# A change to a kernel

A Trainium2 kernel in raw Bass. Each change is traced through the code before it is run; then its result is given, and at the end why.

## The inputs

The reference program's inputs, by name, type and shape:

~~~text
x: float32 [50000, 128]
src: int32 [25000]
dst: int32 [25000]
edge_attr_128: float32 [25000, 128]
edge_type_1001: int32 [25000]
edge_weight: float32 [25000]
L0_gnn_W_self: float32 [2, 128, 128]
L0_gnn_b_self: float32 [2, 128]
L0_gnn_W_neigh: float32 [2, 128, 128]
L0_gnn_b_neigh: float32 [2, 128]
L0_gnn_layer_bias: float32 [2, 128]
L0_gnn_W_agg: float32 [128, 128]
L0_gnn_b_agg: float32 [128]
L1_gnn_W_lin: float32 [128, 128]
L1_gnn_b_lin: float32 [128]
L1_gnn_W_msg: float32 [128, 128]
L1_gnn_b_msg: float32 [128]
L1_gnn_W_upd: float32 [256, 128]
L1_gnn_b_upd: float32 [128]
L2_gnn_W1: float32 [256, 256]
L2_gnn_b1: float32 [256]
L2_gnn_ln_g: float32 [256]
L2_gnn_ln_b: float32 [256]
L2_gnn_W2: float32 [256, 128]
L2_gnn_b2: float32 [128]
L3_gnn_rel_emb: float32 [1001, 128]
L3_gnn_W1: float32 [128, 128]
L3_gnn_W2: float32 [128, 128]
L3_gnn_ln1_g: float32 [128]
L3_gnn_ln1_b: float32 [128]
L3_gnn_ln2_g: float32 [128]
L3_gnn_ln2_b: float32 [128]
~~~

## The kernel

This version passes the check below. Parts that the changes do not touch are left out, as marked.

~~~python
from contextlib import ExitStack
import concourse.bass as bass
from concourse import mybir
F32 = mybir.dt.float32
F16 = mybir.dt.float16
BF16 = mybir.dt.bfloat16
I32 = mybir.dt.int32
U16 = mybir.dt.uint16
ALU = mybir.AluOpType
ACT = mybir.ActivationFunctionType
AX_X = mybir.AxisListType.X
PE_ENGINE = mybir.EngineType.PE
# ... lines 13 to 19 left out
HID = 256
K = 4
ROWS = K * P
GROUPS = -(-N // ROWS)
LAST_NODES = (N - (GROUPS - 1) * ROWS) // K
XROWS = GROUPS * ROWS
# ... lines 26 to 48 left out
def pipeline(engine, n, unroll, stages, tail=1):
    ahead = min(item[1] for item in stages if item)
    stages = [item and (item[0], item[1] - ahead) for item in stages]
    lag_max = max(item[1] for item in stages if item)
    body = 2 * unroll
    first = -(-(lag_max + 4) // body) * body
    end = (n - tail) // body * body
    def step(j, u):
        for item in stages:
            if item is SETTLE:
                engine.drain()
                continue
            stage, lag = item
            slot = (u - lag) % unroll
            q = j + (u - lag - slot) // unroll
            i = q * unroll + slot
            if not isinstance(i, int) or 0 <= i < n:
                stage(i, q, slot)
    for t in range(first):
        step(t // unroll, t % unroll)
    with engine.Fori(first // body, end // body) as j:
        for u in range(body):
            step(2 * j + u // unroll, u % unroll)
    for t in range(end, n + lag_max):
        step(t // unroll, t % unroll)
def later(i, behind):
    return not isinstance(i, int) or i >= behind
def program(nc, t, out):
    ctx = ExitStack()
    with ctx:
# ... lines 79 to 84 left out
        x1_d, xa_d, xc_d, x5_d = (dram(f"nodes_{n}", (XROWS, D)) for n in ("l0", "a", "c", "l3"))
        sum_d = {n: dram(f"sums_{n}", (GROUPS * P, ROWS)) for n in ("l0a", "l0b", "l1", "l2", "l3a", "l3b")}
# ... lines 87 to 242 left out
        sums = node("sums", [P, 8, ROWS])
# ... lines 244 to 248 left out
        sums2 = node("sums2", [P, 4, ROWS])
        loaded_to = node.at
        xT = node("xT", [P, 4, ROWS])
        nT = node("nT", [P, 4, ROWS])
        res = node("res", [P, 4, K, D])
        xout = node("xout", [P, 4, K, D])
# ... lines 255 to 260 left out
        xb = node("xb", [P, 8, K, D])
        xbT = node("xbT", [P, 2, ROWS])
        res_b = node("res_b", [P, 4, K, D])
        hid = node("hid", [P, 4, K, HID])
# ... lines 265 to 318 left out
        WINDOWS = {"l0a": ("dst", SRC, t["x"], "weight"), "l0b": ("dst", SRC, x1_d, "weight"),
                   "l1": ("src", DST, xa_d, "plain"),
                   "l3a": ("dst", SRC, xc_d, "rel"), "l3b": ("dst", SRC, x5_d, "rel")}
# ... lines 322 to 334 left out
        PHASES = ("d0", "d1", "d2", "d3a", "d3b")
        def node_totals(phase):
            front, late_a, late_b = {"d0": (3, 0, 0), "d1": (3, 1, 0), "d2": (4, 1, 0),
                                     "d3a": (2, 1, 0), "d3b": (2, 1, 1)}[phase]
            used = {"d0": "tx xT add iv nT mm below act",
                    "d1": "root0 tx xT add iv nT mm act x2 y res var rstd norm",
                    "d2": "root0 tx xT nT mm res var rstd xb txb xbT hm hc hst root1 hrs hn th hT ob o res2 o2 root2 rstd2 norm",
                    "d3a": "root0 iv nT mm var rstd unit scaled norm act",
                    "d3b": "root0 root2 iv nT mm var rstd unit scaled shifted res2 o2 rstd2 norm"}[phase].split()
# ... lines 344 to 346 left out
            for slot in range(4):
                n = 16 * len(range(slot, GROUPS, 4))
                made[f"ra{slot}"] = late_a * n
# ... lines 350 to 371 left out
        FEEDS = {"d0": "l0a", "d1": "l0b", "d2": "l1", "d3a": "l3a", "d3b": "l3b"}
# ... lines 373 to 426 left out
        def _(sp):
# ... lines 428 to 476 left out
            def nodes(phase, front, front_free, late, ready, dest, lag):
                s = node_s[phase]
                sp.wait_ge(*edge_s[FEEDS[phase]]["step"](BUFFERS[FEEDS[phase]].free_below(loaded_to)))
                def fetch_rows(buf, table):
                    def fetch(i, slot, semaphore):
                        p = LAST_NODES if table.shape[0] == N and isinstance(i, int) and i == GROUPS - 1 else P
                        sp.dma_start(buf[0:p, slot, :, :], table[bass.ds(i * ROWS, p * K), :].rearrange("(p k) d -> p k d", k=K))\
                          .then_inc(semaphore, 16)
                    return fetch
                def fetch_block(buf, table, count):
                    def fetch(i, slot, semaphore):
                        sp.dma_start(buf[0:count, slot, :], table[bass.ds(i * count, count), :]).then_inc(semaphore, 16)
                    return fetch
                def fetch_row_to_all(buf, table):
                    def fetch(i, slot, semaphore):
                        sp.dma_start(buf[:, slot, :], table[bass.ds(i, 1), :].rearrange("a n -> (a n)").partition_broadcast(P))\
                          .then_inc(semaphore, 16)
                    return fetch
                KINDS = {"all": fetch_row_to_all, "rows": fetch_rows, "sums": lambda buf, table: fetch_block(buf, table, P),
                         "inv": lambda buf, table: fetch_block(buf, table, 3), "link": lambda buf, table: fetch_block(buf, table, 3 * K)}
                def load(i, q, slot):
                    if later(i, 8):
                        for f in front_free:
                            held(*s[f](i - 7))
                    if isinstance(i, int) and i < 8:
                        sums_stored(sp, phase, i)
                    elif isinstance(i, int) and i == 8:
                        sums_stored(sp, phase)
                    for kind, buf, table in front:
                        KINDS[kind](buf, table)(i, slot, s[f"in{slot}"].sem)
                def late_load(kind, buf, table, name, free):
                    def stage(i, q, slot):
                        if later(i, 4):
                            held(*s[free](i - 3))
                        KINDS[kind](buf, table)(i, slot % 4, s[f"{name}{slot % 4}"].sem)
                    return stage
                def store(i, q, slot):
                    held(*s[ready](i + 1))
                    p = LAST_NODES if dest is out and isinstance(i, int) and i == GROUPS - 1 else P
                    sp.dma_start(dest[bass.ds(i * ROWS, p * K), :].rearrange("(p k) d -> p k d", k=K),
                                 xout[0:p, slot % 4, :, :]).then_inc(s[f"st{slot % 4}"].sem, 16)
                pipeline(sp, GROUPS, 8, [(load, 0)] + [(late_load(*item[:-1]), item[-1]) for item in late] + [(store, lag)])
                stores_done(sp, phase)
                stage_end(sp)
            edges("l0a", 1)
            nodes("d0", [("rows", xin, t["x"]), ("sums", sums, sum_d["l0a"]), ("inv", inv3, inv_d["l0"])], ["tx", "nT"], [],
                  "act", x1_d, 9)
            edges("l0b", 2)
            nodes("d1", [("rows", xin, x1_d), ("sums", sums, sum_d["l0b"]), ("inv", inv3, inv_d["l0"])], ["tx", "nT"],
# ... lines 526 to 532 stand in the diff
            edges("l3b", 5)
            nodes("d3b", [("sums", sums, sum_d["l3b"]), ("inv", inv3, inv_d["l3"])], ["nT"],
                  [("rows", xin, x5_d, "ra", "mm", 1), ("rows", xres, xc_d, "rb", "shifted", 5)], "norm", out, 13)
        @block.gpsimd
        def _(pool):
            def held(semaphore, value):
                pool.wait_ge(semaphore, value)
                pool.sem_inc(pool_step, 1)
            pool.memset(ident[:, :], 0.0)
            pool.memset(neg_half[:, :], -0.5)
            pool.memset(pos_half[:, :], 0.5)
            pool.memset(below_p[:, :], 0.0)
            pool.memset(upto_p[:, :], 0.0)
            pool.drain().then_inc(s_const, 1)
            pool.wait_ge(s_const, 1)
            pool.affine_select(out=ident[:, :], in_=ident[:, :], compare_op=ALU.not_equal, fill=1.0, base=0,
                               pattern=[[-1, P]], channel_multiplier=1)
            pool.affine_select(out=below_p[:, :], in_=below_p[:, :], compare_op=ALU.is_ge, fill=1.0, base=0,
                               pattern=[[-1, P]], channel_multiplier=1)
            pool.affine_select(out=upto_p[:, :], in_=upto_p[:, :], compare_op=ALU.is_gt, fill=1.0, base=0,
                               pattern=[[-1, P]], channel_multiplier=1)
            pool.iota(node_of[:, :], pattern=[[1, K], [K, P]], base=0, channel_multiplier=0, allow_small_or_imprecise_dtypes=True)
            pool.iota(iota_t[:, :], pattern=[[1, STEPS + 3]], base=0, channel_multiplier=0, allow_small_or_imprecise_dtypes=True)
            pool.iota(iota_p[:, :], pattern=[[P, 2]], base=0, channel_multiplier=1, allow_small_or_imprecise_dtypes=True)
            pool.iota(iota_e[:, :], pattern=[[1, TILES]], base=0, channel_multiplier=TILES, allow_small_or_imprecise_dtypes=True)
            pool.drain().then_inc(s_const, 1)
            def scatter(name, rows):
                n = SORTS.index(name)
                for b in range(BATCHES):
                    if b >= 4:
                        held(s_scat[b % 4], base_of(n, b % 4) + 64 * (b // 4))
                    of = rows(b)
                    for k in range(b * K, b * K + K):
                        pool.indirect_dma_start(out=rec_d[name], out_offset=bass.IndirectOffsetOnAxis(ap=place[name][:, k:k + 1], axis=0),
                                                in_=of(k), in_offset=None)\
                            .then_inc(s_scat[b % 4], 16)
                for b in range(4):
                    held(s_scat[b], base_of(n + 1, b))
                pool.sem_inc(s_scattered, 1)
            def as_placed(b):
                if b % 7 == 0:
                    held(s_place, b // 7 + 1)
                if b % 4 == 3:
# ... lines 576 to 609 left out
                            .then_inc(s[f"got{b % 4}"].sem, 16)
            def add_x(i, q, slot):
                s = node_s["d1"]
                held(*s["xT"](i + 1))
                held(*s[f"in{slot}"](48 * (q + 1)))
                pool.tensor_tensor(sums[:, slot, :], sums[:, slot, :], xT[:, slot % 4, :], ALU.add).then_inc(s["add"].sem, 1)
            def join(i, q, slot):
                s = node_s["d1"]
                held(*s["act"](i + 1))
                if later(i, 2):
                    held(*s["y"](i - 1))
                pool.tensor_tensor(x2T[:, slot % 2, :], above[:, slot % 2, :], below[:, slot % 2, :], ALU.subtract)\
                    .then_inc(s["x2"].sem, 1)
            def scale(phase, layer):
                s = node_s[phase]
                def stage(i, q, slot):
                    held(*s["unit"](i + 1))
                    pool.tensor_tensor(aff[:, slot, :, :], aff[:, slot, :, :],
                                       g3[:, layer:layer + 1, :].to_broadcast([P, K, D]), ALU.mult).then_inc(s["scaled"].sem, 1)
                return stage
            def power(phase, n, ready, done):
                s = node_s[phase]
                def stage(i, q, slot):
                    held(*s[ready](i + 1))
                    at = slot % 4
                    pool.tensor_tensor(rstd[:, n, at, :], vare[:, n, at, :], neg_half[:, :], ALU.pow)\
                        .then_inc(s[f"root{n}"].sem, 1)
                    held(*s[f"root{n}"](i + 1))
                    pool.tensor_tensor(shift[:, n, at, :], negmean[:, n, at, :], rstd[:, n, at, :], ALU.mult)\
                        .then_inc(s[done].sem, 1)
                return stage
            def rel_rows(half):
                b = half // 2
                if half % 2 == 0 and b >= 4:
                    held(rel_put[b % 4], 16 * (b // 4))
                for k in range(2 * (half % 2), 2 * (half % 2) + 2):
                    pool.indirect_dma_start(out=rel_get[:, b % 4, k, :], out_offset=None, in_=rel_d,
                                            in_offset=bass.IndirectOffsetOnAxis(ap=sorted_by["dst"][:, b * K + k, TYPE:TYPE + 1], axis=0))\
                        .then_inc(rel_got[b % 4], 16)
            def rel_store(b):
                held(rel_got[b % 4], 64 * (b // 4 + 1))
                pool.dma_start(rel_edge_d[:, b * K:(b + 1) * K, :], rel_get[:, b % 4, :, :]).then_inc(rel_put[b % 4], 16)
            def d2():
# ... lines 653 to 662 stand in the diff
                    if i % 2 and 4 <= i < GROUPS + 4:
                        rel_store(i // 2 - 2)
                for b in range(4):
                    held(rel_put[b], 16 * len(range(b, BATCHES, 4)))
            def beside(phase, last, work):
                work()
                for name in last:
                    held(*node_s[phase][name](GROUPS))
                pool.sem_inc(s_stage, 1)
            edges("l0a", 1)
            beside("d0", (), lambda: scatter("src", as_turned))
            edges("l0b", 2)
            beside("d1", ("add", "x2", "rstd"), lambda: pipeline(pool, GROUPS, 8, [(add_x, 4), (join, 8), (power("d1", 0, "var", "rstd"), 12)]))
            edges("l1", 3)
            beside("d2", ("hrs", "rstd", "rstd2"), d2)
            edges("l3a", 4)
            beside("d3a", ("scaled", "rstd"), lambda: pipeline(pool, GROUPS, 8, [(scale("d3a", 0), 8), (power("d3a", 0, "var", "rstd"), 6)]))
            edges("l3b", 5)
            beside("d3b", ("scaled", "rstd", "rstd2"), lambda: pipeline(pool, GROUPS, 8, [(scale("d3b", 1), 8), (power("d3b", 0, "var", "rstd"), 6),
                                                      (power("d3b", 2, "o2", "rstd2"), 10)]))
        @block.vector
        def _(dve):
            dve.memset(dst_i[:, :], int(NO_NODE))
            dve.memset(src_i[:, :], int(NO_NODE))
            dve.memset(type_i[:, :], 0)
            dve.memset(weight[:, :], 0.0)
            dve.drain().then_inc(s_cdve, 1)
            dve.memset(bias3[:, :], 0.0)
            dve.memset(bmsg_k[:, :], 0.0)
            dve.memset(brow[:, :, :], 0.0)
            dve.drain().then_inc(s_cdve, 1)
            dve.memset(ones[:, :], 1.0)
            dve.memset(link3[:, :, :], 1.0)
            dve.memset(ahead[:, 0, :], 0.0)
            dve.wait_ge(s_const, 2)
            dve.tensor_copy(ident_bf[:, :], ident[:, :])
            dve.tensor_scalar(pad[:, :], iota_e[:, :], float(E), None, ALU.is_ge)
            dve.drain().then_inc(s_cdve, 1)
            def members(name, nodes):
                dve.tensor_scalar(part_i[:, :], nodes[:, :], 9, None, ALU.arith_shift_right)
                dve.tensor_scalar(key_i[:, :], nodes[:, :], ROWS - 1, None, ALU.bitwise_and)
                dve.drain()
# ... lines 705 to 766 left out
            def lows(name):
                n = SORTS.index(name)
                def some(i):
                    for j in range(28):
                        if not isinstance(i, int) or j >= 4:
# ... lines 772 to 952 left out
            def row_stats(*items, behind=1):
                def rows(n, buf, given):
                    def stage(i, q, slot):
                        for there in given:
                            dve.wait_ge(*there(i + 1))
                        for k in range(K):
                            dve.bn_stats(stat[:, n, k, :], buf[:, slot % buf.shape[1], k, :])
                    return stage
                def halves(n):
                    def stage(i, q, slot):
                        for k in range(K):
                            dve.bn_aggr(mv[:, n, slot % 4, k, :], stat[:, n, k, :])
                    return stage
                def moments(n, done):
                    def stage(i, q, slot):
                        at = slot % 4
                        dve.tensor_scalar(negmean[:, n, at, :], mv[:, n, at, :, 0:1].rearrange("p k a -> p (k a)"), -1.0, None, ALU.mult)
                        dve.tensor_scalar(vare[:, n, at, :], mv[:, n, at, :, 1:2].rearrange("p k a -> p (k a)"), EPS, None, ALU.add)\
                           .then_inc(done.sem, 1)
                    return stage
                return ([SETTLE] + [(rows(n, buf, given), lag) for lag, n, buf, done, *given in items] +
                        [(moments(n, done), lag + 1) for lag, n, buf, done, *given in items if behind] +
                        [SETTLE] + [(halves(n), lag) for lag, n, buf, done, *given in items] +
                        ([] if behind else [SETTLE] + [(moments(n, done), lag) for lag, n, buf, done, *given in items]))
            def loaded(s, q, slot, count):
                dve.wait_ge(*s[f"in{slot}"](16 * count * (q + 1)))
            def loaded_late(s, q, slot):
                dve.wait_ge(*s[f"ra{slot % 4}"](16 * (2 * q + slot // 4 + 1)))
            def rows_of(bank):
                return ps[:, bank, :].rearrange("p (k d) -> p k d", k=K)
            def average(s, bank, ready=None, front=None, banks=2):
                def stage(i, q, slot):
# ... lines 985 to 989 left out
                    if later(i, 4):
                        dve.wait_ge(*s["mm"](i - 3))
                    dve.tensor_tensor(nT[:, slot % 4, :], sums[:, slot, :], ps[:, bank + slot % banks, :], ALU.mult).then_inc(s["nT"].sem, 1)
                return stage
            def d0():
                s = node_s["d0"]
                def add_x(i, q, slot):
                    loaded(s, q, slot, 3)
                    dve.wait_ge(*s["xT"](i + 1))
                    dve.tensor_tensor(sums[:, slot, :], sums[:, slot, :], xT[:, slot % 4, :], ALU.add).then_inc(s["add"].sem, 1)
                def leaky(i, q, slot):
                    dve.wait_ge(*s["below"](i + 1))
                    if later(i, 4):
                        dve.wait_ge(*s[f"st{slot % 4}"](16 * (2 * q + slot // 4)))
                    dve.scalar_tensor_tensor(out=xout[:, slot % 4, :, :].rearrange("p k d -> p (k d)"), in0=ps[:, 4 + slot % 4, :],
                                             scalar=0.0, in1=below[:, slot % 2, :], op0=ALU.max, op1=ALU.subtract).then_inc(s["act"].sem, 1)
                pipeline(dve, GROUPS, 8, [SETTLE, (average(s, 0, "add"), 5), (add_x, 4), (leaky, 8)])
            def d1():
                s = node_s["d1"]
                def residual(i, q, slot):
                    dve.wait_ge(*s["y"](i + 1))
                    loaded_late(s, q, slot)
                    if later(i, 4):
                        dve.wait_ge(*s["norm"](i - 3))
                    dve.tensor_tensor(res[:, slot % 4, :, :], rows_of(6 + slot % 2), xres[:, slot % 4, :, :], ALU.add).then_inc(s["res"].sem, 1)
                pipeline(dve, GROUPS, 8, [(average(s, 0, "add"), 5), (residual, 10)] + row_stats((10, 0, res, s["var"])))
                nodes_of_steps("src")
            def d2():
                s = node_s["d2"]
                def residual(i, q, slot):
                    dve.wait_ge(*s["mm"](i + 1))
                    if later(i, 4):
                        dve.wait_ge(*s["xb"](i - 3))
                    dve.scalar_tensor_tensor(out=res[:, slot % 4, :, :], in0=rows_of(0), scalar=0.0,
                                             in1=xin[:, slot, :, :], op0=ALU.max, op1=ALU.add).then_inc(s["res"].sem, 1)
                def mean(i, q, slot):
                    loaded(s, q, slot, 4)
                    if later(i, 4):
                        dve.wait_ge(*s["mm"](i - 3))
                    dve.tensor_tensor(nT[:, slot % 4, :], sums[:, slot, :], inv_all[:, slot, :], ALU.mult).then_inc(s["nT"].sem, 1)
                def hidden(i, q, slot):
                    if isinstance(i, int) and i == 0:
                        sums_stored(dve, "d2")
                    dve.wait_ge(*s["hm"](i + 1))
                    if later(i, 4):
                        dve.wait_ge(*s["th"](i - 3))
                    dve.tensor_tensor(hid[:, slot % 4, :, :], ps[:, 4:6, :].rearrange("p b (j d) -> p (b j) d", j=2),
                                      b_hid[:, :].rearrange("p (a d) -> p a d", a=1).to_broadcast([P, K, HID]), ALU.add)\
                       .then_inc(s["hc"].sem, 1)
                def hidden_norm(i, q, slot):
                    dve.wait_ge(*s["hrs"](i + 1))
                    at = slot % 4
                    for k in range(K):
                        last = dve.tensor_scalar(hid[:, at, k, :], hid[:, at, k, :], mv[:, 1, at, k, 0:1],
                                          rstd[:, 1, at, k:k + 1], ALU.subtract, ALU.mult)
                    last.then_inc(s["hn"].sem, 1)
                def last_residual(i, q, slot):
                    dve.wait_ge(*s["o"](i + 1))
                    if later(i, 4):
# ... lines 1049 to 1056 stand in the diff
                    dve.wait_ge(*s["scaled"](i + 1))
                    a = aff[:, slot, :, :]
                    if not layer:
                        dve.tensor_tensor(a, a, b3[:, layer:layer + 1, :].to_broadcast([P, K, D]), ALU.add).then_inc(s["norm"].sem, 1)
                        return
                    dve.wait_ge(*s["shifted"](i + 1))
                    dve.tensor_tensor(a, a, rows_of(6 + slot % 2), ALU.add).then_inc(s["res2"].sem, 1)
                pipeline(dve, GROUPS, 8, [(average(s, 4, None, 2), 3), (add_beta, 9)] +
                         row_stats((5, 0, products_d3, s["var"], s["mm"]), *([(9, 2, aff, s["o2"])] if layer else []), behind=0))
            def nodes(phase):
                phase()
                stage_end(dve)
            edges("l0a", 1)
            nodes(d0)
            edges("l0b", 2)
            nodes(d1)
            edges("l1", 3)
            nodes(d2)
            edges("l3a", 4)
            nodes(lambda: d3("d3a", 0))
            edges("l3b", 5)
            nodes(lambda: d3("d3b", 1))
        @block.scalar
        def _(act):
            act.wait_ge(s_cdve, 1)
            for name, tile in (("src", src_i), ("edge_type_1001", type_i), ("edge_weight", weight)):
                for part, ap in edge_parts(name, tile):
                    act.dma_start(part, ap).then_inc(s_eload, 16)
            act.dma_start(rel_in[:, :, :], t["L3_gnn_rel_emb"].rearrange("(p r) d -> p r d", r=11)).then_inc(s_rel_in, 16)
            for b in range(BATCHES):
                if b >= ROW_RING:
                    act.wait_ge(s_scat[b % 4], 64 * (b // 4 - 1))
                if b == 0:
                    act.wait_ge(s_record, 1)
                for part, ap in attr_parts(b):
                    act.dma_start(part, ap).then_inc(s_row[b % ROW_RING], 16)
                act.dma_start(row[:, b % ROW_RING, :, 0:FIELDS], record[:, b * K:b * K + K, :]).then_inc(s_row[b % ROW_RING], 16)
            act.wait_ge(s_cdve, 3)
            reload(act, "dst")
            act.wait_ge(s_sorted, 16)
            stage_end(act)
            def edges(name, n):
# ... lines 1099 to 1102 left out
                halves = ((0, sum_d[name]), (1, sum_d["l2"]))[0:1 + w.pair]
# ... lines 1104 to 1125 left out
            def norm(phase, dest, done, free, rows=None, n=0, ready="rstd"):
                rows = res if rows is None else rows
                s = node_s[phase]
                ring = dest.shape[1]
                def stage(i, q, slot):
                    at = slot % 4
                    act.wait_ge(*s[ready](i + 1))
                    if later(i, ring):
                        if free:
                            act.wait_ge(*s[free](i - ring + 1))
                        else:
                            act.wait_ge(*s[f"st{at}"](16 * (2 * q + slot // 4)))
                    for k in range(K):
                        last = act.activation(dest[:, slot % ring, k, :], rows[:, slot % rows.shape[1], k, :], ACT.Identity,
                                              bias=shift[:, n, at, k:k + 1], scale=rstd[:, n, at, k:k + 1])
                    last.then_inc(s[done].sem, 1)
                return stage
            def copy_xT(s, bank=2, banks=2):
                def stage(i, q, slot):
                    act.wait_ge(*s["tx"](i + 1))
                    if later(i, 4):
                        act.wait_ge(*s["mm"](i - 3))
                    act.activation(xT[:, slot % 4, :], ps[:, bank + slot % banks, :], ACT.Copy).then_inc(s["xT"].sem, 1)
                return stage
            def d0():
                s = node_s["d0"]
                def negative(i, q, slot):
                    act.wait_ge(*s["mm"](i + 1))
                    if later(i, 2):
                        act.wait_ge(*s["act"](i - 1))
                    act.activation(below[:, slot % 2, :], ps[:, 4 + slot % 4, :], ACT.Relu, scale=-SLOPE).then_inc(s["below"].sem, 1)
                pipeline(act, GROUPS, 8, [(negative, 7), (copy_xT(s), 3)])
            def d1():
                s = node_s["d1"]
                def leaky(i, q, slot):
                    act.wait_ge(*s["mm"](i + 1))
                    if later(i, 2):
                        act.wait_ge(*s["x2"](i - 1))
                    act.activation(above[:, slot % 2, :], ps[:, 4 + slot % 2, :], ACT.Relu, bias=b_l0b[:, :])
                    act.activation(below[:, slot % 2, :], ps[:, 4 + slot % 2, :], ACT.Relu, bias=b_below[:, :], scale=-SLOPE)\
                       .then_inc(s["act"].sem, 1)
                pipeline(act, GROUPS, 8, [(leaky, 7), (copy_xT(s), 3), (norm("d1", xout, "norm", None), 13)])
            def d2():
                s = node_s["d2"]
                def copy_xbT(i, q, slot):
                    act.wait_ge(*s["txb"](i + 1))
                    if later(i, 2):
                        act.wait_ge(*s["hm"](i - 1))
                    act.activation(xbT[:, slot % 2, :], ps[:, 2, :], ACT.Copy).then_inc(s["xbT"].sem, 1)
                def silu(i, q, slot):
                    act.wait_ge(*s["th"](i + 1))
                    if later(i, 2):
                        act.wait_ge(*s["o"](i - 1))
                    for h in range(2):
                        last = act.activation(hidT[:, slot % 2, h, :], ps[:, 6 + h, :], ACT.Silu, bias=ln_b[:, h:h + 1], scale=ln_g[:, h:h + 1])
                    last.then_inc(s["hT"].sem, 1)
                def last_bias(i, q, slot):
                    if later(i, 1):
# ... lines 1184 to 1191 stand in the diff
                    act.wait_ge(*s["norm"](i + 1))
                    if later(i, 4):
                        act.wait_ge(*s[f"st{slot % 4}"](16 * (2 * q + slot // 4)))
                    act.activation(xout[:, slot % 4, :, :], aff[:, slot, :, :], ACT.Relu).then_inc(s["act"].sem, 1)
                pipeline(act, GROUPS, 8, [(norm("d3b", xout, "norm", None, aff, 2, "rstd2"), 11) if layer else (relu, 10),
                                          (norm(phase, aff, "unit", "norm" if layer else "act", products_d3), 7)])
            def nodes(phase):
                phase()
                stage_end(act)
            edges("l0a", 1)
            nodes(d0)
            edges("l0b", 2)
            nodes(d1)
            edges("l1", 3)
            nodes(d2)
            edges("l3a", 4)
            nodes(lambda: d3("d3a", 0))
            edges("l3b", 5)
            nodes(lambda: d3("d3b", 1))
        @block.tensor
        def _(pe):
            def four_members(name, chunk):
                return member[:, bass.ds(chunk * K, K), :].rearrange("p k b -> p (k b)")
            def over_four(ap):
                return ap.rearrange("p (a b) -> p a b", a=1).to_broadcast([ap.shape[0], K, GROUPS])
            def moved(name):
                n = SORTS.index(name)
                for i in range(BATCHES):
                    pe.wait_ge(s_member, 4 * n + K * i // BATCHES + 1)
                    if (K * i + K - 1) // BATCHES > K * i // BATCHES:
                        pe.wait_ge(s_member, 4 * n + (K * i + K - 1) // BATCHES + 1)
                    h = i % CHUNKS % 2
                    last = pe.matmul(ps[:, 2 + h, 0:K * GROUPS], ident_bf[:, :], four_members(name, i), start=(i < 2),
                                     stop=(i >= BATCHES - 2), skip_group_check=True)
                last.then_inc(s_hist, 1)
                pe.wait_ge(s_summed, n + 1)
                pe.matmul(ps[0:GROUPS, 6, 0:P], in_all[:, :], ones[:, :], start=True, stop=True, skip_group_check=True).then_inc(s_total, 1)
                for h in range(2):
                    x = ps[:, 4 + h, 0:K * GROUPS]
                    pe.matmul(x, below_p[:, :], over_four(in_all[:, :]), start=True, stop=False, skip_group_check=True)
                    pe.matmul(x, ident[:, :], ahead[:, K * h:K * h + K, :].rearrange("p q b -> p (q b)"), start=False, stop=False,
                              skip_group_check=True)
# ... lines 1234 to 1251 left out
            def counted(name):
# ... lines 1253 to 1255 left out
                def some(i):
                    for j in range(28):
                        pe.wait_ge(s_low, TILES * n + i * 28 + j + 1)
                        pe.matmul(ps[0:GROUPS, 1, :], member[:, bass.ds(i * 28 + j, 1), :].rearrange("p a b -> p (a b)"),
                                  low_hit[:, j % 4, :], start=(isinstance(i, int) and j == 0), stop=False, skip_group_check=True)\
# ... lines 1261 to 1292 left out
            def edges(name, n):
# ... lines 1294 to 1305 left out
                def products(i, slot, bank):
# ... lines 1307 to 1317 left out
                for q in range(FOURS):
# ... lines 1319 to 1322 left out
                    for j in range(min(K, STEPS - K * q)):
                        products(K * q + j, of[j], of[K + j])
# ... lines 1325 to 1330 left out
            def first(i):
                return isinstance(i, int) and i == 0
            def transposes(s, phase, front):
                def stage(i, q, slot):
# ... lines 1335 to 1337 left out
                    if later(i, 2):
                        pe.wait_ge(*s["xT"](i - 1))
# ... lines 1340 to 1343 left out
            def spread(s, bank, front, phase=None):
                def stage(i, q, slot):
# ... lines 1346 to 1348 left out
                    if later(i, 2):
                        pe.wait_ge(*s["nT"](i - 1))
# ... lines 1351 to 1356 left out
            def d0():
                s = node_s["d0"]
                def products(i, q, slot):
                    pe.wait_ge(*s["xT"](i + 1))
                    pe.wait_ge(*s["nT"](i + 1))
                    if later(i, 4):
                        pe.wait_ge(*s["act"](i - 3))
                    b = 4 + slot % 4
                    bias(b, BL0, K, D)
                    for k in range(K):
                        c = slice(k * P, (k + 1) * P)
                        pe.matmul(ps[:, b, c], xT[:, slot % 4, c], w_self[:, 0, :], start=False, stop=False, skip_group_check=True)
                        last = pe.matmul(ps[:, b, c], nT[:, slot % 4, c], w_neigh[:, 0, :], start=False, stop=(k == K - 1),
                                         skip_group_check=True)
                    last.then_inc(s["mm"].sem, 1)
                pipeline(pe, GROUPS, 8, [(products, 6), (transposes(s, "d0", 3), 2), (spread(s, 0, 3, "d0"), 4)])
            def d1():
                s = node_s["d1"]
                def products(i, q, slot):
                    pe.wait_ge(*s["xT"](i + 1))
                    pe.wait_ge(*s["nT"](i + 1))
                    if later(i, 2):
                        pe.wait_ge(*s["act"](i - 1))
                    b = 4 + slot % 2
                    pe.matmul(ps[:, b, :], w_self[:, 1, :], xT[:, slot % 4, :], start=True, stop=False)
                    pe.matmul(ps[:, b, :], w_neigh[:, 1, :], nT[:, slot % 4, :], start=False, stop=True).then_inc(s["mm"].sem, 1)
                def final(i, q, slot):
                    pe.wait_ge(*s["x2"](i + 1))
                    if later(i, 2):
                        pe.wait_ge(*s["res"](i - 1))
                    b = 6 + slot % 2
                    bias(b, BAGG, K, D)
                    for k in range(K):
                        c = slice(k * P, (k + 1) * P)
                        last = pe.matmul(ps[:, b, c], x2T[:, slot % 2, c], w_agg[:, :], start=False, stop=(k == K - 1), skip_group_check=True)
                    last.then_inc(s["y"].sem, 1)
                pipeline(pe, GROUPS, 8, [(final, 9), (products, 6), (transposes(s, "d1", 3), 2), (spread(s, 0, 3, "d1"), 4)])
                pe.wait_ge(*s["res"](GROUPS))
                nodes_of_steps("src")
            def d2():
                s = node_s["d2"]
                def turn(i, q, slot):
                    if first(i):
                        groups_out(pe, "d2", GROUPS - 2)
                    pe.wait_ge(*s[f"in{slot}"](16 * 4 * (q + 1)))
                    if later(i, 1):
                        pe.wait_ge(*s["xT"](i))
                    if later(i, 4):
                        pe.wait_ge(*s["xbT"](i - 3))
                    for k in range(K):
                        last = pe.transpose(ps[:, 2, k * P:(k + 1) * P], xin[:, slot, k, :], ident[:, :])
                    last.then_inc(s["tx"].sem, 1)
                def products(i, q, slot):
                    if first(i):
                        groups_out(pe, "d2", GROUPS)
                    pe.wait_ge(*s["xT"](i + 1))
                    pe.wait_ge(*s["nT"](i + 1))
                    if later(i, 1):
                        pe.wait_ge(*s["res"](i))
                    pe.matmul(ps[:, 0, :], link3[:, slot, :], bmsg_k[:, :], start=True, stop=False, skip_group_check=True)
                    for k in range(K):
                        c = slice(k * P, (k + 1) * P)
                        pe.matmul(ps[:, 0, c], xT[:, slot % 4, c], w_c1[:, :], start=False, stop=False, skip_group_check=True)
                        last = pe.matmul(ps[:, 0, c], nT[:, slot % 4, c], w_c2[:, :], start=False, stop=(k == K - 1), skip_group_check=True)
                    last.then_inc(s["mm"].sem, 1)
                def turn_again(i, q, slot):
                    pe.wait_ge(*s["xb"](i + 1))
                    pe.wait_ge(*s["xT"](min(i + 4, GROUPS) if isinstance(i, int) else i + 4))
                    for k in range(K):
                        last = pe.transpose(ps[:, 2, k * P:(k + 1) * P], xb[:, slot, k, :], ident[:, :])
                    last.then_inc(s["txb"].sem, 1)
                def hidden(i, q, slot):
                    pe.wait_ge(*s["xbT"](i + 1))
                    pe.wait_ge(*s[f"ra{slot % 4}"](16 * (2 * q + slot // 4 + 1)))
                    if later(i, 1):
                        pe.wait_ge(*s["hc"](i))
                    for b in range(2):
                        for j in range(2):
                            k = 2 * b + j
                            c = slice(k * P, (k + 1) * P)
                            o = ps[:, 4 + b, j * HID:(j + 1) * HID]
                            pe.matmul(o, xbT[:, slot % 2, c], w_h[:, 0, :], start=(j == 0), stop=False, skip_group_check=True)
                            last = pe.matmul(o, sums2[:, slot % 4, c], w_h[:, 1, :], start=False, stop=(j == 1), skip_group_check=True)
                    last.then_inc(s["hm"].sem, 1)
                def turn_hidden(i, q, slot):
                    pe.wait_ge(*s["hn"](i + 1))
                    if later(i, 1):
                        pe.wait_ge(*s["hT"](i))
                    for h in range(2):
                        for k in range(K):
                            last = pe.transpose(ps[:, 6 + h, k * P:(k + 1) * P], hid[:, slot % 4, k, h * P:(h + 1) * P], ident[:, :])
                    last.then_inc(s["th"].sem, 1)
                def last_products(i, q, slot):
                    pe.wait_ge(*s["hT"](i + 1))
                    pe.wait_ge(*s["ob"](i + 1))
                    for k in range(K):
                        c = slice(k * P, (k + 1) * P)
                        for h in range(2):
# ... lines 1455 to 1461 stand in the diff
                    if first(i):
                        groups_out(pe, phase, GROUPS)
                    pe.wait_ge(*s[f"ra{slot % 4}"](16 * (2 * q + slot // 4 + 1)))
                    pe.wait_ge(*s["nT"](i + 1))
                    if later(i, 4):
                        pe.wait_ge(*s["unit"](i - 3))
                    pe.matmul(ps[:, slot % 4, :], ident[:, :], xin[:, slot % 4, :, :].rearrange("p k d -> p (k d)"), start=True, stop=False,
                              skip_group_check=True)
                    for k in range(K):
                        c = slice(k * P, (k + 1) * P)
                        last = pe.matmul(ps[:, slot % 4, c], nT[:, slot % 4, c], w_r[:, layer, :], start=False, stop=(k == K - 1),
                                         skip_group_check=True)
                    last.then_inc(s["mm"].sem, 1)
                def shifted(i, q, slot):
                    pe.wait_ge(*s[f"rb{slot % 4}"](16 * (2 * q + slot // 4 + 1)))
                    if later(i, 2):
                        pe.wait_ge(*s["res2"](i - 1))
                    b = 6 + slot % 2
                    bias(b, BLN, K, D)
                    pe.matmul(ps[:, b, :], ident[:, :], xres[:, slot % 4, :, :].rearrange("p k d -> p (k d)"), start=False, stop=True,
                              skip_group_check=True).then_inc(s["shifted"].sem, 1)
                pipeline(pe, GROUPS, 8, ([(shifted, 8)] if layer else []) + [(products, 4), (spread(s, 4, 2), 2)])
            def nodes(phase):
                phase()
                stage_end(pe)
            edges("l0a", 1)
            nodes(d0)
            edges("l0b", 2)
            nodes(d1)
            edges("l1", 3)
            nodes(d2)
            edges("l3a", 4)
            nodes(lambda: d3("d3a", 0))
            edges("l3b", 5)
            nodes(lambda: d3("d3b", 1))
_TURNED = ("L0_gnn_W_self", "L0_gnn_W_neigh", "L0_gnn_W_agg", "L1_gnn_W_lin", "L1_gnn_W_msg", "L3_gnn_W1", "L3_gnn_W2")
def kernel(**inputs):
    import numpy as _np
    import concourse.bacc as _bacc
    from concourse import mybir as _mybir
    from concourse.bass_utils import run_bass_kernel_spmd as _run
    nc = _bacc.Bacc("TRN2", target_bir_lowering=False, num_devices=1)
# ... lines 1504 to 1515 left out
~~~

## The check

Each version is built for the chip and then run in the instruction-level simulator with its race detector on. The run must end, and the outputs must be finite and agree with the reference within bounds. A version can fail by a data race, a semaphore race, a deadlock, NaN or inf, wrong values, a read of memory that it has not written, or a refusal by the build. The simulator fills memory that was never written with NaN and refuses most reads of bytes that still belong to an earlier tile. The race detector takes semaphore waits and drains, with what follows from them, as order. Queue order serves between TensorE's matmuls and transposes, except in the row-tile case below; on another engine it does not order a compute instruction's write after an earlier compute instruction's read, whatever the distance. It also counts as data races, when nothing orders them, two engines on one PSUM bank and 32-partition quadrant, reads included; two matmuls from different row tiles of one tiling mode into one bank and quadrant; and two Pool instructions in which different Q7 cores both read or both write the same 16 partitions, the cores being counted from each operand's start partition. A wait on an engine's compute instruction covers its earlier compute instructions. Most reads of SBUF or PSUM bytes last written under another tensor's name are refused, padding included.

## Change 1, to the kernel above

~~~diff
--- before.py
+++ after.py
@@ -526,7 +526,7 @@
                   [("rows", xres, t["x"], "ra", "res", 7)], "norm", xa_d, 14)
             edges("l1", 3)
             nodes("d2", [("rows", xin, xa_d), ("sums", sums, sum_d["l1"]), ("all", inv_all, inv_d["l1"]), ("link", link3, linked_d)],
-                  ["res", "nT", "mm"], [("sums", sums2, sum_d["l2"], "ra", "hm", 2)], "norm", xc_d, 13)
+                  ["res", "nT", "mm"], [("sums", sums2, sum_d["l2"], "ra", "hm", 2)], "norm", xc_d, 10)
             edges("l3a", 4)
             nodes("d3a", [("sums", sums, sum_d["l3a"]), ("inv", inv3, inv_d["l3"])], ["nT"], [("rows", xin, xc_d, "ra", "mm", 1)],
                   "act", x5_d, 12)
@@ -653,10 +653,10 @@
                 hidden_root = power("d2", 1, "hst", "hrs")
                 first_root = power("d2", 0, "var", "rstd")
                 last_root = power("d2", 2, "o2", "rstd2")
-                for i in range(GROUPS + 11):
+                for i in range(GROUPS + 8):
                     if i < GROUPS:
                         rel_rows(i)
-                    for root, behind in ((hidden_root, 7), (first_root, 3), (last_root, 11)):
+                    for root, behind in ((hidden_root, 5), (first_root, 2), (last_root, 8)):
                         g = i - behind
                         if 0 <= g < GROUPS:
                             root(g, g // 8, g % 8)
@@ -1049,8 +1049,8 @@
                         dve.wait_ge(*s["norm"](i - 3))
                     dve.scalar_tensor_tensor(out=res_b[:, slot % 4, :, :], in0=xb[:, slot, :, :], scalar=2.0,
                                              in1=rows_of(1), op0=ALU.mult, op1=ALU.add).then_inc(s["res2"].sem, 1)
-                pipeline(dve, GROUPS, 8, [(last_residual, 10), (hidden, 6), (hidden_norm, 8), (residual, 2), (mean, 1)] +
-                         row_stats((7, 1, hid, s["hst"]), (3, 0, res, s["var"]), (11, 2, res_b, s["o2"]), behind=0))
+                pipeline(dve, GROUPS, 8, [(last_residual, 8), (hidden, 5), (hidden_norm, 6), (residual, 2), (mean, 1)] +
+                         row_stats((5, 1, hid, s["hst"]), (2, 0, res, s["var"]), (8, 2, res_b, s["o2"]), behind=0))
             def d3(phase, layer):
                 s = node_s[phase]
                 def add_beta(i, q, slot):
@@ -1184,8 +1184,8 @@
                         act.wait_ge(*s["res2"](i))
                     act.activation(ps[:, 1, :].rearrange("p (k d) -> p k d", k=K),
                                    b_out[:, :].rearrange("p (a d) -> p a d", a=1).to_broadcast([P, K, D]), ACT.Copy).then_inc(s["ob"].sem, 1)
-                pipeline(act, GROUPS, 8, [(silu, 9), (copy_xbT, 5), (last_bias, 9), (copy_xT(s, 2, 1), 1), (norm("d2", xb, "xb", "res2"), 4),
-                                          (norm("d2", xout, "norm", None, res_b, 2, "rstd2"), 12)])
+                pipeline(act, GROUPS, 8, [(silu, 7), (copy_xbT, 4), (last_bias, 7), (copy_xT(s, 2, 1), 1), (norm("d2", xb, "xb", "res2"), 3),
+                                          (norm("d2", xout, "norm", None, res_b, 2, "rstd2"), 9)])
             def d3(phase, layer):
                 s = node_s[phase]
                 def relu(i, q, slot):
@@ -1455,7 +1455,7 @@
                             last = pe.matmul(ps[:, 1, c], hidT[:, slot % 2, h, c], w_o[:, h, :], start=False,
                                              stop=(k == K - 1 and h == 1), skip_group_check=True)
                     last.then_inc(s["o"].sem, 1)
-                pipeline(pe, GROUPS, 8, [(last_products, 10), (turn_hidden, 9), (hidden, 6), (turn_again, 5), (products, 2), (turn, 1)])
+                pipeline(pe, GROUPS, 8, [(last_products, 8), (turn_hidden, 7), (hidden, 5), (turn_again, 4), (products, 2), (turn, 1)])
             def d3(phase, layer):
                 s = node_s[phase]
                 def products(i, q, slot):
~~~

### Trace

1. The diff, hunk by hunk.
 - SP, d2: the lag of `store` into `xc_d` goes from 13 to 10. It touches `xout` and the `st0..3` semaphores.
 - Pool, d2: the loop shrinks from `GROUPS + 11` to `GROUPS + 8`. The root distances go from 7, 3, 11 to 5, 2, 8 (`hst`→`hrs`, `var`→`rstd`, `o2`→`rstd2`).
 - DVE, d2: `last_residual` 10→8, `hidden` 6→5, `hidden_norm` 8→6. `row_stats` goes from 7, 3, 11 to 5, 2, 8. Among the buffers are `hid`, `res`, `res_b`, `stat`, `mv`.
 - ACT, d2: `silu` 9→7, `copy_xbT` 5→4, `last_bias` 9→7, norm into `xb` 4→3, norm into `xout` 12→9. `copy_xT` keeps 1. PSUM banks 1, 2, 6, 7.
 - PE, d2: `last_products` 10→8, `turn_hidden` 9→7, `hidden` 6→5, `turn_again` 5→4. `products` (2) and `turn` (1) stay. PSUM banks 0, 1, 2, 4 to 7.
 No shape, buffer or semaphore is added.

2. SP. `pipeline` subtracts the smallest lag, here 0, so step t does `load(t)`, `late_load(t-2)`, `store(t-10)`. `store` has `held(*s[ready](i + 1))` with ready "norm". Norm for group g sits at ACT lag 9, ahead of 10. `late_load` of group 4 waits `s["hm"](1)` at SP step 6, while hm of group 0 belongs to lag 5. These distances agree with the new lags.

3. Pool. At i = 2 `first_root(0)` waits `var(1)`; at i = 5 `hidden_root(0)` waits `hst(1)`; at i = 8 `last_root(0)` waits `o2(1)`. The last trip is i = GROUPS+7, which gives `last_root` g = GROUPS-1, so every group is served. The embedded `rel_store(i // 2 - 2)` is guarded by odd `i` with `4 <= i < GROUPS + 4`, and GROUPS+4 lies below the new end GROUPS+8, so no store is lost. Pool order in a step is hidden, first, last. Their inputs at the same DVE step come from `moments`, which are issued in the order hid, res, res_b. The orders agree.

4. DVE. At step t, in lags before normalisation, the order is `last_residual(t-8)`, `hidden(t-5)`, `hidden_norm(t-6)`, `residual(t-2)`, `mean(t-1)`, then drain, `bn_stats` of hid(t-5), res(t-2), res_b(t-8), drain, `bn_aggr`, drain, `moments`. Does `bn_stats` read rows written in the same step unordered? With `behind=0`, SETTLE emits `engine.drain()` before the rows, before the halves and before the moments, so those writes are ordered. `hidden_norm(t-6)` waits `hrs(i + 1)`, whose statistics were issued at step t-1, before it in the queue. Closed.

5. ACT. Step t is `silu(t-7)`, `copy_xbT(t-4)`, `last_bias(t-7)`, `copy_xT(t-1)`, `norm xb(t-3)`, `norm xout(t-9)`. `silu` waits `th(i + 1)`, which PE makes in `turn_hidden(t-7)`, and `copy_xbT` waits `txb`, which PE makes in `turn_again(t-4)`. Both are same-step partners, and PE issues `turn_hidden` before `turn_again`, as ACT consumes them. `copy_xT(t-1)` waits `act.wait_ge(*s["tx"](i + 1))`, made by PE's `turn(t-1)`, which is last in the PE step. So ACT reaches `copy_xT` only behind `copy_xbT(t-4)`.

6. PE. Smallest lag is 1, so at normalised step T the order is `last_products(T-7)`, `turn_hidden(T-6)`, `hidden(T-4)`, `turn_again(T-3)`, `products(T-1)`, `turn(T)`. The listing `[(last_products, 8), (turn_hidden, 7), (hidden, 5), (turn_again, 4), (products, 2), (turn, 1)]` is issued left to right by `for item in stages`.
 `hidden(T-4)` waits `xbT(i + 1)`, made by the ACT copy paired with `turn_again(T-4)` of the step before. `turn_hidden(T-6)` waits `hn` of that group, which DVE makes one lag earlier. `last_products(T-7)` waits `hT` and `ob`, both ACT lag 7, one step earlier. These close.

7. `turn_again` has a second wait that the diff leaves alone: `pe.wait_ge(*s["xT"](min(i + 4, GROUPS) if isinstance(i, int) else i + 4))`. The unit of that argument follows from `products`, which for group i waits `s["xT"](i + 1)`. So `s["xT"](i + 4)` means the copies of groups 0 to i+3 are finished. Is group i+3 already turned when PE reaches this wait?
 Old lags: normalised `turn_again` 4, `turn` 0. At step T, i = T-4 and the wait covers groups up to T-1. `turn(T-1)` was issued in the step before. The wait could be met.
 New lags: normalised 3 and 0. At step T, i = T-3 and the wait covers groups up to T. `turn(T)` is the last item of this same step, after the wait on the same queue.

8. The first trips by hand, on PE in d2, new version.
 - T=0: `turn(0)`, `tx` reaches 1.
 - T=1: `products(0)`, `turn(1)`. `turn` for i=1 waits `s["xT"](1)`, met by `copy_xT(0)`.
 - T=2: `products(1)`, `turn(2)`; `tx` reaches 3, and ACT can bring `xT` to 3.
 - T=3: `turn_again(0)` comes first among the live items. It waits `xb(1)`, which the chain mm, res, var, rstd, norm can give. It then waits `s["xT"](4)`.
 `xT` reaches 4 only by `copy_xT(3)`, which begins `act.wait_ge(*s["tx"](4))`. The fourth `tx` increment is `last.then_inc(s["tx"].sem, 1)` in `turn(3)`, which stands behind `turn_again(0)` and `products(2)` on PE. PE cannot pass its own wait.

9. Could something else raise `xT` in d2? The printed increments of `xT` are in `copy_xT`, one per group. The `min(..., GROUPS)` clamp takes effect only near the last groups and cannot lower 4 at i = 0. T=3 lies in the unrolled prologue, where i is a Python int, so the value is the plain 4. ACT is stopped independently too: for group 0 `copy_xbT` needs `txb(1)`, which `turn_again(0)` has not made, and it comes ahead of `copy_xT(3)`. The cycle holds on every schedule.

10. Bank 2 is shared by `turn` and `turn_again`. `turn(T)` waits `s["xbT"](i - 3)`, covering xbT groups up to T-4, while the `turn_again` just before it wrote group T-3 there. With the new distance that wait no longer covers the ACT read of bank 2 for group T-3. That would be an unordered overwrite, but it needs PE to get past `turn_again(0)`, which step 8 rules out.

11. Accesses before the stop: d2 executes `turn` 0 to 2, `products` 0 and 1, and their copies, residuals and first norm. `turn(1)` waits `xT(1)` before reusing bank 2, and `products(1)` waits `res(1)` before reusing bank 0. No unordered access shows there, so nothing printed fails earlier.

12. Forecast: the certain fault is the wait of `turn_again(0)` for `xT` at 4 ahead of `turn(3)` on the same TensorE queue. PE stops, then ACT, DVE, Pool and SP run dry. The bank 2 hazard of step 10 lies beyond that point. A deadlock is expected.

Verdict before the run: it deadlocks (chance of passing: 2 in 100).

### Result

The version deadlocked.

~~~text
DeadlockException: Deadlock detected!
simulate(): machine quiescent with 22 timeline(s) still parked — deadlock:
  core 0 I-10503: parked on SemWait { wait: SyncWait { sync_type: semaphore, id: 228, ant_name: Some("n_var"), wait_mode: sem_ge_imm, wait_value: Some(101), wait_reg: None }, receive_overhead_ns: 8 }
  core 0 I-21035: parked on SemWait { wait: SyncWait { sync_type: semaphore, id: 201, ant_name: Some("n_mm"), wait_mode: sem_ge_imm, wait_value: Some(199), wait_reg: None }, receive_overhead_ns: 7 }
  core 0 I-2257: parked on SemWait { wait: SyncWait { sync_type: semaphore, id: 234, ant_name: Some("n_hm"), wait_mode: sem_ge_imm, wait_value: Some(1), wait_reg: None }, receive_overhead_ns: 0 }
  core 0 I-31820: parked on SemWait { wait: SyncWait { sync_type: semaphore, id: 232, ant_name: Some("n_txb"), wait_mode: sem_ge_imm, wait_value: Some(1), wait_reg: None }, receive_overhead_ns: 8 }
[cut]
~~~

## Trying a fix

Step 8 found it. `n_txb` 1 is `copy_xbT(0)`, `n_mm` 199 is `residual(2)` needing `products(2)`, `n_var` 101 is `first_root(2)`, and `n_hm` 1 is the late load of group 4. `turn_again` must ask one copy less, and `turn` one `xbT` more (step 10).

~~~diff
--- before.py
+++ after.py
@@ -1402,6 +1402,6 @@
                     if later(i, 1):
                         pe.wait_ge(*s["xT"](i))
-                    if later(i, 4):
-                        pe.wait_ge(*s["xbT"](i - 3))
+                    if later(i, 3):
+                        pe.wait_ge(*s["xbT"](i - 2))
                     for k in range(K):
                         last = pe.transpose(ps[:, 2, k * P:(k + 1) * P], xin[:, slot, k, :], ident[:, :])
@@ -1422,5 +1422,5 @@
                 def turn_again(i, q, slot):
                     pe.wait_ge(*s["xb"](i + 1))
-                    pe.wait_ge(*s["xT"](min(i + 4, GROUPS) if isinstance(i, int) else i + 4))
+                    pe.wait_ge(*s["xT"](min(i + 3, GROUPS) if isinstance(i, int) else i + 3))
                     for k in range(K):
                         last = pe.transpose(ps[:, 2, k * P:(k + 1) * P], xb[:, slot, k, :], ident[:, :])
~~~

`turn_again(T-3)` now waits for the copy of group T-1, turned one step earlier. `turn(T)` waits for `xbT` of group T-3, whose transpose stands just before it; on ACT `copy_xbT` precedes `copy_xT`, so no cycle forms and bank 2 is read before each overwrite. The other rings keep explicit waits that hold at the shorter lags. The remaining risk is a dependence in left-out lines that the deadlock hid. Chance of passing: 88 in 100.

The patched version passed the check.

The pass confirms that the two waits together let d2 run to its end with no race or wrong value; the patched version was not run on a chip. The patch cures the fault and keeps every shortened lag. The new `xbT` wait orders `turn` behind one more bank 2 copy, which is needed there. That hunk was not run alone, so its need rests on the code.

## Why change 1 failed

The rule comes from `pipeline`: stages are issued in list order on one queue, so a stage may wait only for work whose TensorE part stands before it. In the earlier kernel `turn_again` trailed `turn` by four steps, so `turn` of group i+3 had been issued one step before, and `i - 3` still covered the last `turn_again`.

A chip would hang too: the Trainium skill's page on debugging hangs names unsatisfiable semaphore waits as a cause.

The trace in hindsight. The forecast of a deadlock was right. Steps 7 and 8 decided it, by counting that `turn_again(0)` needs the fourth `xT` while `turn(3)` is still behind it. Step 9 relied on the printed increments of `xT`. The printed part of the message does not show TensorE's own wait; the wait for `n_txb` at 1 shows that `turn_again(0)` had not finished.

The bank 2 hazard of step 10 was never run by itself, since the deadlock came first. The patched version does not have it, because `s["xbT"](i - 2)` covers group T-3.

To carry over. When a change alters the lag between two stages on one in-order queue, recount every wait whose constant encodes the old distance, both the look-ahead (`i + 4`) and the look-back (`i - 3`), both on the first trip that reaches it and in the steady step.
